# A change to a kernel

A Trainium2 kernel in raw Bass. Each change is traced through the code before it is run; then its result is given, and at the end why.

## The inputs

From the reference program:

~~~python
kernel_name = 'mk_recurrent_d2_jaxref_r8_1ae5a8'
~~~

The reference program's inputs, by name, type and shape:

~~~text
L0_attn_x: float32 [4, 1024, 256]
L0_attn_wq: float32 [256, 256]
L0_attn_wk: float32 [256, 256]
L0_attn_wv: float32 [256, 256]
L0_attn_wo: float32 [256, 256]
L0_ffn_w1: float32 [704, 256]
L0_ffn_w2: float32 [704, 256]
L0_ffn_w3: float32 [256, 704]
L1_attn_W_attn: float32 [256, 768]
L1_attn_b_attn: float32 [768]
L1_attn_W_proj: float32 [256, 256]
L1_attn_b_proj: float32 [256]
L1_ffn_w_gate: float32 [256, 1024]
L1_ffn_w_up: float32 [256, 1024]
L1_ffn_w_down: float32 [1024, 256]
~~~

## The kernel

This version passes the check below. Parts that the changes do not touch are left out, as marked.

~~~python
from contextlib import ExitStack
import concourse.bass as bass
from concourse import mybir
F32 = mybir.dt.float32
F32R = mybir.dt.float32r
BF16 = mybir.dt.bfloat16
ALU = mybir.AluOpType
ACT = mybir.ActivationFunctionType
AX = mybir.AxisListType
P = 128
BANK = 512
B, T, D = 4, 1024, 256
HEADS, DH = 16, 16
KI = D // P
TILES = T // P
HG = 4
GROUPS = HEADS // HG
# ... lines 18 to 23 left out
SPLITS = 96
# ... lines 25 to 32 left out
BASE = 512
# ... lines 34 to 37 left out
class SplitWeights:
    def __init__(self, nc, name, matrices):
# ... lines 40 to 45 left out
        self.high_done = nc.alloc_semaphore(f"{name}_high_done")
        self.low_done = nc.alloc_semaphore(f"{name}_low_done")
    def load(self, sp):
        for (dram, _, _, at, w), s in zip(self.pieces, self.loaded):
            sp.dma_start(self.raw[:, at:at + w], dram).then_inc(s, 16)
    def scalar(self, act):
        for (_, high, _, at, w), s in zip(self.pieces, self.loaded):
            act.wait_ge(s, 16)
            self.nc.scalar.activation(high, self.raw[:, at:at + w], ACT.Copy).then_inc(self.high_done, 1)
# ... lines 55 to 60 left out
    def vector(self, dve, i):
        _, high, low, at, w = self.pieces[i]
        dve.wait_ge(self.high_done, i + 1)
        self.nc.vector.tensor_tensor(low, self.raw[:, at:at + w], high.bitcast(F32),
                                     ALU.subtract).then_inc(self.low_done, 1)
    def ready(self, engine):
        engine.wait_ge(self.low_done, len(self.pieces))
class TernaryWeights:
# ... lines 69 to 87 left out
    def load(self, sp):
        raw = self.areas()[0]
        for (dram, _, at, w), s in zip(self.pieces, self.loaded):
            sp.dma_start(raw[:, at:at + w], dram).then_inc(s, 16)
# ... lines 92 to 120 left out
    def vector(self, dve, i):
        raw, second, _, _, above, below = self.areas()
        _, out, at, w = self.pieces[i]
        cols = slice(at, at + w)
        self.nc.vector.tensor_scalar(second[:, cols], raw[:, cols], below[:, i:i + 1], None,
                                     ALU.is_lt).then_inc(self.below_done, 1)
        dve.wait_ge(self.below_done, i + 1)
        self.nc.vector.scalar_tensor_tensor(out, raw[:, cols], above[:, i:i + 1], second[:, cols],
                                            ALU.is_gt, ALU.subtract).then_inc(self.parts_done, 1)
    def ready(self, engine):
        engine.wait_ge(self.parts_done, self.n)
def layer_norm(nc, dve, k, section, sems, bufs):
    x_loaded, bn_done, stats_done, rstd_done, xn_done, stood_alone, turned = sems
    x_in, xn, bn, mv, var_eps, rstd = bufs
    if section == 0:
        dve.wait_ge(x_loaded, BASE + (k + 1) * 16)
    if section < 2:
        for i in (2 * section, 2 * section + 1):
            nc.vector.bn_stats(bn[:, i], x_in[:, i]).then_inc(bn_done, 1)
# ... lines 140 to 149 left out
    if section >= 2:
        for i in (2 * section - 4, 2 * section - 3):
            ins = nc.vector.tensor_scalar(xn[:, i], x_in[:, i], mv[:, i, 0:1], rstd[:, i:i + 1],
                                          ALU.subtract, ALU.mult)
        if section == 3:
            ins.then_inc(xn_done, 1)
def ffn_pass(nc, known, layer, x_dram, g_dram, weights, w_up_parts, w_down_parts, consts):
# ... lines 157 to 159 left out
    BT = BANK // P
# ... lines 161 to 163 left out
    with ExitStack() as ctx:
# ... lines 165 to 170 left out
        x_in = sb("x_in", [P, BT, D], F32)
# ... lines 172 to 176 left out
        minus_half = sb("minus_half", [P, BT], F32)
        xT = [sb(f"xT{i}", [P, 2, KI, BANK], F32R) for i in range(2)]
        act_gate = sb("act_gate", [P, 2, BANK], F32)
        hid = sb("hid", [P, 2, NCH, BANK], F32)
        hT = [sb(f"hT{i}", [P, 2, NCH, BANK], F32R) for i in range(2)]
        sig = sb("sig", [P, 2, BANK], F32)
        g_out = sb("g_out", [P, BT, D], F32)
        if sparse:
            mag = sb("mag", [P, NCH, BANK], F32)
            beats = sb("beats", [P, 6, BANK], BF16)
            votes = sb("votes", [P, 4, BANK], BF16)
            half_votes = sb("half_votes", [P, 4, BANK], BF16)
        ps_up = ctx.enter_context(nc.psum_tensor(f"f{layer}_ps_up", [P, 4, BANK], F32))
        ps_xT = ctx.enter_context(nc.psum_tensor(f"f{layer}_ps_xT", [P, KI, BANK], F32))
        ps_down = ctx.enter_context(nc.psum_tensor(f"f{layer}_ps_down", [P, 2, BANK], F32))
        weights.raw = sb("raw", [P, weights.columns], F32)[:]
        weights.total = ps_down[:, 0]
        x_loaded, bn_done, stats_done, rstd_done, xn_done = (
            sem("x_loaded"), sem("bn_done"), sem("stats_done"), sem("rstd_done"), sem("xn_done"))
        half_set, stood_alone = sem("half_set"), sem("stood_alone")
        turned, xT_high, xT_ready = sem("turned"), sem("xT_high"), sem("xT_ready")
        gate_full, up_full, gate_taken, hid_done = sem("gate_full"), sem("up_full"), sem("gate_taken"), sem("hid_done")
        mag_done, beats_done, votes_done, kept = sem("mag_done"), sem("beats_done"), sem("votes_done"), sem("kept")
        high_done, low_done = sem("high_done"), sem("low_done")
        down_done, sig_done, g_done, g_stored = sem("down_done"), sem("sig_done"), sem("g_done"), sem("g_stored")
        block = ctx.enter_context(nc.Block())
        ident = consts[:, C_IDENT:C_IDENT + P]
        def n_par(half, m):
            return (half * NCH + m) % 2
        x_v = x_dram.rearrange("(k i p) d -> k p i d", i=BT, p=P)
        g_v = g_dram.rearrange("(k i p) d -> k p i d", i=BT, p=P)
        def rows(v, k):
            return v[bass.ds(k, 1)].rearrange("o p i d -> p (o i) d")
        def over_blocks(engine, periods):
            periods(0, 0, "first")
            with engine.Fori(0, BLOCKS // 2 - 1) as i:
                periods(i * 2 + 1, 1, "body")
                periods(i * 2 + 2, 0, "body")
# ... lines 215 to 220 stand in the diff
                sp.wait_ge(xn_done, BASE + k)
                sp.dma_start(x_in[:], rows(x_v, k)).then_inc(x_loaded, 16)
# ... lines 223 to 230 stand in the diff
                body(k)
                store(k - 3)
            store(BLOCKS - 3)
            store(BLOCKS - 2)
            store(BLOCKS - 1)
            sp.wait_ge(g_stored, BASE + 16 * BLOCKS)
        @block.gpsimd
        def _(pool):
            nc.gpsimd.memset(minus_half[:], -0.5).then_inc(half_set, 1)
            pool.wait_ge(half_set, BASE + 1)
            def inverse_deviation(k):
                pool.wait_ge(stats_done, BASE + k * 5 + 5)
                nc.gpsimd.tensor_tensor(rstd[:], var_eps[:], minus_half[:], ALU.pow).then_inc(rstd_done, 1)
            def low_parts(k, half):
                for m in range(NCH):
                    n = k * 2 * NCH + half * NCH + m
                    w = MEMB[half * NCH + m]
                    pool.wait_ge(high_done, BASE + n + 1)
                    nc.gpsimd.tensor_tensor(hT[1][0:w, half, m], hid[0:w, half, m], hT[0][0:w, half, m].bitcast(F32),
                                            ALU.subtract).then_inc(low_done, 1)
            def periods(k, odd, kind):
                if kind != "last":
                    inverse_deviation(k + 1)
                if kind != "first":
                    low_parts(k - 1, 1)
                low_parts(k, 0)
            inverse_deviation(0)
            over_blocks(pool, periods)
            low_parts(BLOCKS - 1, 1)
        @block.scalar
        def _(act):
            def take_xT(k, odd):
                for ki in range(KI):
                    act.wait_ge(turned, BASE + k * KI + ki + 1)
                    if ki == 0:
                        act.wait_ge(up_full, BASE + (k - 1) * 2 * NCH)
                    nc.scalar.activation(xT[0][:, odd, ki], ps_xT[:, ki], ACT.Copy).then_inc(xT_high, 1)
            def chunk_gate(k, half, m):
# ... lines 269 to 281 left out
            def high_part(k, half, m):
# ... lines 283 to 287 left out
                nc.scalar.activation(hT[0][0:w, half, m], hid[0:w, half, m], ACT.Copy).then_inc(high_done, 1)
# ... lines 289 to 316 left out
            weights.scalar(act)
# ... lines 318 to 322 left out
        ln_sems = (x_loaded, bn_done, stats_done, rstd_done, xn_done, stood_alone, turned)
        ln_bufs = (x_in, xn, bn, mv, var_eps, rstd)
        @block.vector
        def _(dve):
            def low_xT(k, odd):
                for ki in range(KI):
                    dve.wait_ge(xT_high, BASE + k * KI + ki + 1)
                    nc.vector.tensor_tensor(xT[1][:, odd, ki], ps_xT[:, ki], xT[0][:, odd, ki].bitcast(F32),
                                            ALU.subtract).then_inc(xT_ready, 1)
            def hidden(k, half, m):
# ... lines 333 to 336 left out
                dve.wait_ge(low_done, BASE + (k * 2 + half - 2) * NCH + m + 1)
                nc.vector.tensor_tensor(hid[0:w, half, m], ps_up[0:w, 2 * n_par(half, m) + 1],
                                        act_gate[0:w, n_par(half, m)], ALU.mult).then_inc(hid_done, 1)
            def two_of_four(k, half, section):
# ... lines 341 to 348 left out
                if section == 1:
                    dve.wait_ge(beats_done, BASE + q * 6 + 6)
                    first = [(0, 1, ALU.add), (3, 0, ALU.subtract), (5, 1, ALU.subtract), (2, 4, ALU.add)]
                    for c, (i, j, op) in enumerate(first):
                        nc.vector.tensor_tensor(half_votes[:, c], beats[:, i], beats[:, j], op).then_inc(votes_done, 1)
                if section == 2:
                    second = [(2, ALU.add), (4, ALU.add), (3, ALU.subtract), (5, ALU.add)]
# ... lines 356 to 386 left out
            weights.ones(dve)
            for m in range(4):
                layer_norm(nc, dve, 0, m, ln_sems, ln_bufs)
            weights.vector_begin(dve)
            low_xT(0, 0)
            for i in range(len(weights.pieces)):
                weights.vector(dve, i)
# ... lines 394 to 400 left out
        def _(pe):
# ... lines 402 to 423 left out
            def down(k, half):
                q = k * 2 + half
                pe.wait_ge(low_done, BASE + (q + 1) * NCH)
# ... lines 427 to 447 left out
            weights.tensor(pe)
            turn(0)
            weights.ready(pe)
# ... lines 451 to 453 left out
SLOTS = 48
LEAD = 18
LN_WORK = {(0, 19): ("aggregate", 0, 0), (1, 4): ("aggregate", 1, 0)}
# ... lines 457 to 474 left out
PART_SLOTS = ((23, 27, 31, 35), (17, 21, 25, 29))
# ... lines 476 to 484 left out
def paced():
# ... lines 486 to 490 left out
    load = [tile_width(tile) + 64 for tile in range(SLOTS)]
    scale = sum(load) / sum(map(sum, shares))
    beside, tile, done, share = [], 0, 0, 0
    for own, v_own in shares:
        here = []
        for upto in (share + own + v_own / 2, share + own + v_own):
            here.append([])
            while tile < SLOTS and done + load[(tile + LEAD) % SLOTS] / 2 <= upto * scale:
                done += load[(tile + LEAD) % SLOTS]
# ... lines 500 to 534 left out
PER = len(order_of("body"))
def attention_pass(nc, known, layer, x_dram, g_dram, out_dram, stack_dram, weights, w_parts, w_out_parts, gammas, consts,
# ... lines 537 to 539 left out
    HT = TILES // 2
# ... lines 541 to 543 left out
    with ExitStack() as ctx:
# ... lines 545 to 552 left out
        x_in = sb("x_in", [P, HT, D], F32)
# ... lines 554 to 559 left out
        qk = sb("qk", [P, 2, BANK], F32)
        rest = sb("rest", [P, 2, BANK], F32)
        parts = sb("parts", [P, 2, 3, T], BF16)
        q_stack = sb("q_stack", [P, HEADS, T], BF16)
        k_stack = sb("k_stack", [P, HEADS, T], BF16)
        v = sb("v", [P, TILES, HEADS, VW], F32)
# ... lines 566 to 578 left out
        x_old = sb("x_old", [P, 4, D], F32)
# ... lines 580 to 585 left out
        weights.raw = probs[:].rearrange("p n w -> p (n w)")[:, 0:weights.columns]
        weights.total = ps_exp[:, 0]
        x_loaded, bn_done, stats_done, rstd_done, xn_done = (
            sem("x_loaded"), sem("bn_done"), sem("stats_done"), sem("rstd_done"), sem("xn_done"))
        x_1_loaded = sem("x_1_loaded")
        const_set, dve_set, stood_alone = sem("const_set"), sem("dve_set"), sem("stood_alone")
        small_full = sem("small_full")
        xT_high, xT_ready = sem("xT_high"), sem("xT_ready")
        qk_ready, high_done, rest_done, mid_done, low_done = (
            sem("qk_ready"), sem("high_done"), sem("rest_done"), sem("mid_done"), sem("low_done"))
# ... lines 596 to 602 left out
        pv_turned, inverted, pair_done, turned_back = sem("pv_turned"), sem("inverted"), sem("pair_done"), sem("turned_back")
        attn_high, attn_ready = sem("attn_high"), sem("attn_ready")
        ends_loaded = [sem("ends_loaded_even"), sem("ends_loaded_odd")]
        out_stored = [sem("out_stored_even"), sem("out_stored_odd")]
        s_done, gated, x_added = sem("s_done"), sem("gated"), sem("x_added")
        block = ctx.enter_context(nc.Block())
        ident = consts[:, C_IDENT:C_IDENT + P]
        x_half = x_dram.rearrange("(k i p) d -> k p i d", i=HT, p=P)
        x_pair = x_dram.rearrange("(k i p) d -> k p i d", i=2, p=P)
        g_pair = g_dram.rearrange("(k i p) d -> k p i d", i=2, p=P)
        out_pair = out_dram.rearrange("(k i p) d -> k p i d", i=2, p=P)
        def rows(view, k):
            return view[bass.ds(k, 1)].rearrange("o p i d -> p (o i) d")
        def pair_of(buf, i):
            return buf[:, 2 * (i % 2):2 * (i % 2) + 2]
        def flat(ap):
            return ap.rearrange("p i d -> p (i d)")
        order = {"before": BEFORE, "first": order_of("first"), "body": order_of("body"),
                 "last": order_of("last"), "behind": OUTS}
        def small_count(kind, it, key):
            n = order[kind].index(key) + 1
            if kind == "before":
                return n
            n = n + len(BEFORE)
            if kind == "first":
                return n
            n = n + len(order["first"])
            if kind == "behind":
                return n + (B - 2) * PER + len(order["last"])
            return n + (it - 1) * PER
        def small_bank(kind, item):
            return (ps_pv if kind == "before" and BEFORE.index(item) % 2 else ps_small)[:, 0]
        def group_no(b, g):
            return b * GROUPS + g
        def step_no(b, g, s):
            return group_no(b, g) * len(STEPS) + s
        def width(t, j):
            start = max(j * P, t * BANK)
# ... lines 641 to 651 stand in the diff
            def store_parts(b, c):
                sp.wait_ge(low_done, BASE + (b * KI + c) * 4 + 4)
                sp.wait_ge(stack_loaded[c], BASE + b * 192)
                sp.dma_start(stack_dram[c].rearrange("q w p t -> p q w t"), parts[:]).then_inc(parts_stored, 16)
            def load_stack(b, c):
                sp.wait_ge(parts_stored, BASE + (b * KI + c + 1) * 16)
                sp.wait_ge(pv_done, BASE + step_no(b - 1, 2 * c + 1, len(STEPS) - 1) + 1)
                for s in range(SPLITS // DH):
                    for dst, w, which in ((q_stack, 0, Q_PARTS[s]), (k_stack, 1, K_PARTS[s])):
                        sp.dma_start(dst[s * DH:(s + 1) * DH, c * HC:(c + 1) * HC, :],
                                     stack_dram[c, w, which].rearrange("(h d) t -> d h t", d=DH)).then_inc(stack_loaded[c], 16)
            def load_max(b, g):
                if g == 0:
                    sp.wait_ge(const_set, BASE + CONSTS_SET)
                sp.wait_ge(maxT_ready, BASE + group_no(b, g) + 1)
                for h in range(HG):
                    sp.dma_start(q_stack[MAX_AT:P, g * HG + h, :],
                                 maxT[h * MAXROWS:(h + 1) * MAXROWS, :]).then_inc(maxT_loaded, 16)
            def load_ends(b, i):
                sp.wait_ge(out_stored[i % 2], BASE + (b * 2 + i // 2) * 16)
                sp.dma_start(pair_of(x_old, i), rows(x_pair, b * 4 + i)).then_inc(ends_loaded[i % 2], 16)
                sp.dma_start(pair_of(g_in, i), rows(g_pair, b * 4 + i)).then_inc(ends_loaded[i % 2], 16)
            def store_ends(b, i):
                sp.wait_ge(x_added, BASE + b * 4 + i + 1)
                sp.dma_start(rows(out_pair, b * 4 + i), pair_of(x_old, i)).then_inc(out_stored[i % 2], 16)
            def sequence(b, kind):
                more = kind != "last"
                if more:
                    load_x(b + 1, 0)
                if kind != "first":
                    load_stack(b, 1)
                    store_ends(b - 1, 2)
                    store_ends(b - 1, 3)
                else:
                    sp.wait_ge(xT_ready, BASE + 2 * KI)
                load_ends(b, 0)
                load_ends(b, 1)
                if more:
                    load_x(b + 1, 1)
                load_max(b, 1)
                if more:
                    store_parts(b + 1, 0)
                load_max(b, 2)
                if more:
                    load_stack(b + 1, 0)
                    store_parts(b + 1, 1)
                load_max(b, 3)
                store_ends(b, 0)
                if more:
                    load_max(b + 1, 0)
# ... lines 702 to 709 stand in the diff
            load_max(0, 0)
            sequence(0, "first")
            with sp.Fori(1, B - 1) as b:
                sequence(b, "body")
            sequence(B - 1, "last")
            store_ends(B - 1, 2)
# ... lines 716 to 721 stand in the diff
            pool.wait_ge(const_set, BASE + 1)
# ... lines 723 to 741 stand in the diff
                pool.wait_ge(exp_done, BASE + step_no(b, g, s) * HG + HG)
                pool.sem_inc(stood_alone, 1)
                block_ = probs[:, at:at + HG, 0:P]
                nc.gpsimd.affine_select(block_, block_, [[0, HG], [1, P]], ALU.is_ge, zero, base=0,
                                        channel_multiplier=-1).then_inc(masked, 1)
            def split_max(b, g):
                gn = group_no(b, g)
                pool.wait_ge(max_step, BASE + gn * 4 + 1)
                pool.wait_ge(maxT_ready, BASE + gn)
                pool.sem_inc(stood_alone, 1)
                top = max_parts[:].rearrange("p i h w -> p h i w")
                nc.gpsimd.tensor_copy(top[:, :, :, 0], max_tmp[:, 0]).then_inc(max_step, 1)
                pool.wait_ge(max_step, BASE + gn * 4 + 2)
                nc.gpsimd.tensor_tensor(max_tmp[:, 1], max_tmp[:, 0], top[:, :, :, 0], ALU.subtract).then_inc(max_step, 1)
                pool.wait_ge(max_step, BASE + gn * 4 + 3)
                pool.sem_inc(stood_alone, 1)
                nc.gpsimd.tensor_copy(top[:, :, :, 1], max_tmp[:, 1]).then_inc(max_step, 1)
                pool.wait_ge(max_step, BASE + gn * 4 + 4)
                nc.gpsimd.tensor_tensor(top[:, :, :, 2], max_tmp[:, 1], top[:, :, :, 1], ALU.subtract).then_inc(max_split, 1)
            def normalise(b, g, t):
                no = group_no(b, g) * 2 + t
                pool.wait_ge(inverted, BASE + no + 1)
                pool.wait_ge(turned_back, BASE + (b * KI + g // 2) * 2 + t - 1)
                nc.gpsimd.tensor_tensor(pair[:, t, :, g % 2], turned[:, :, 0:DH],
                                        inverse[:].unsqueeze(2).broadcast_to([P, BLKS, DH]),
                                        ALU.mult).then_inc(pair_done, 1)
            def low_attention(b, c, t):
                no = (b * KI + c) * 2 + t
                pool.wait_ge(attn_high, BASE + no + 1)
                cols = slice(t * BANK, (t + 1) * BANK)
                nc.gpsimd.tensor_tensor(attn[1][:, c, cols], attn_raw[:], attn[0][:, c, cols].bitcast(F32),
                                        ALU.subtract).then_inc(attn_ready, 1)
            def add(b, i):
                no = b * 4 + i
                pool.wait_ge(ends_loaded[i % 2], BASE + (b * 2 + i // 2 + 1) * 32)
                pool.wait_ge(s_done, BASE + no + 1)
                gate, new = flat(pair_of(g_in, i)), flat(pair_of(x_old, i))
                nc.gpsimd.tensor_tensor(gate, s_scaled[:, i % 2], gate, ALU.mult).then_inc(gated, 1)
                pool.wait_ge(gated, BASE + no + 1)
                nc.gpsimd.tensor_tensor(new, gate, new, ALU.add).then_inc(x_added, 1)
            def sequence(b, kind):
                at, last = small_work(kind), kind == "last"
                for g in range(GROUPS):
                    bg, gg = (b, g - 1) if g else (b - 1, GROUPS - 1)
                    for n in range(SLOTS):
                        item = at[g].get(n, ("",))
                        if not last and LN_WORK.get((g, n), ("",))[0] == "aggregate":
                            inverse_deviation(b + 1, LN_WORK[g, n][1])
                        if n == TURN_SLOT:
                            normalise(b, g, 0)
                        if n == TURN_SLOT - BEHIND and (g or kind != "first"):
# ... lines 793 to 801 stand in the diff
                            low_attention(bg, gg // 2, 1)
                        if n == SPLIT_MAX_SLOT and not (last and g == GROUPS - 1):
                            split_max(b + (g + 1) // GROUPS, (g + 1) % GROUPS)
                        if item[0] == "o":
                            add(owner(item, b), item[1])
                        if n % HG == HG - 1 and n // HG in DIAGONAL:
                            mask(b, g, n // HG)
            nc.gpsimd.memset(q_stack[SPLITS:P].bitcast(F32), 0.0).then_inc(const_set, 1)
            pool.wait_ge(const_set, BASE + 2)
            inverse_deviation(0, 0)
            inverse_deviation(0, 1)
# ... lines 813 to 823 stand in the diff
                sequence(b, "body")
            sequence(B - 1, "last")
            normalise(B - 1, GROUPS - 1, 1)
            low_attention(B - 1, 1, 1)
            for _, i in OUTS:
                add(B - 1, i)
        @block.scalar
        def _(act):
            def take_xT(sec, it, b, u, ki):
                act.wait_ge(small_full, BASE + small_count(sec, it, ("x", u, ki)))
                nc.scalar.activation(xT[0][:, ki, u * BANK:(u + 1) * BANK], small_bank(sec, ("x", u, ki)),
                                     ACT.Copy).then_inc(xT_high, 1)
            def take_qk(sec, it, b, what, c, u):
                n = (2 if what == "k" else 0) + u
                no = (b * KI + c) * 4 + n
                act.wait_ge(small_full, BASE + small_count(sec, it, (what, c, u)))
                act.wait_ge(rest_done, BASE + no - 1)
                scale, bias = 1.0, 0.0
                if what == "q":
                    scale = s_qscale if layer == 0 else DH ** -0.5
                if biased:
                    at = (S_QB if what == "q" else S_KB) + c
                    bias = small[:, at:at + 1]
                src = small_bank(sec, (what, c, u))
                nc.scalar.activation(qk[:, n % 2], src, ACT.Identity, scale=scale, bias=bias).then_inc(qk_ready, 1)
                w, cols = n // 2, slice((n % 2) * BANK, (n % 2 + 1) * BANK)
                act.wait_ge(parts_stored, BASE + (b * KI + c) * 16)
                act.wait_ge(qk_ready, BASE + no + 1)
                nc.scalar.activation(parts[:, w, 0, cols], src, ACT.Identity, scale=scale,
                                     bias=bias).then_inc(high_done, 1)
            def middle_part(b, c, n):
                no = (b * KI + c) * 4 + n
                w, cols = n // 2, slice((n % 2) * BANK, (n % 2 + 1) * BANK)
                act.wait_ge(rest_done, BASE + no + 1)
                nc.scalar.activation(parts[:, w, 1, cols], rest[:, n % 2], ACT.Copy).then_inc(mid_done, 1)
            def take_v(sec, it, b, c, u):
                act.wait_ge(small_full, BASE + small_count(sec, it, ("v", c, u)))
                act.wait_ge(pv_done, BASE + step_no(b - 1, 2 * c + 1, len(STEPS) - 1) + 1)
                act.wait_ge(const_set, BASE + CONSTS_SET)
# ... lines 863 to 874 left out
            def exponential(b, g, n):
                s, h = n // HG, n % HG
                no = step_no(b, g, s) * HG + h
                _, w = width(*STEPS[s])
                act.wait_ge(exp_full, BASE + no + 1)
                act.wait_ge(pv_done, BASE + step_no(b, g, s) + 1 - RP // HG)
                nc.scalar.activation(probs[:, n % RP, 0:w], ps_exp[:, n % NE, 0:w], ACT.Exp).then_inc(exp_done, 1)
            def sequence(b, kind):
                at, last = small_work(kind), kind == "last"
                for g in range(GROUPS):
                    for n in range(SLOTS):
# ... lines 886 to 888 left out
                        if g in (1, 2) and n in PART_SLOTS[g - 1] and not last:
                            middle_part(b + 1, g - 1, PART_SLOTS[g - 1].index(n))
# ... lines 891 to 897 left out
            def small_item(sec, it, key, b):
# ... lines 899 to 901 left out
                elif kind in "qk":
# ... lines 903 to 907 left out
            weights.scalar(act)
            for key in BEFORE:
                small_item("before", 0, key, 0)
                if key[0] in "qk":
                    middle_part(0, key[1], (2 if key[0] == "k" else 0) + key[2])
            sequence(0, "first")
            with act.Fori(1, B - 1) as b:
                sequence(b, "body")
# ... lines 916 to 918 left out
        def _(dve):
            nc.vector.memset(mask_add[:, 0:BANK - P], 0.0).then_inc(dve_set, 1)
            nc.vector.tensor_copy(mask_add[:, BANK - P:BANK], consts[:, C_MAXMASK:C_MAXMASK + P]).then_inc(dve_set, 1)
            nc.vector.tensor_copy(ident_b[:], ident).then_inc(dve_set, 1)
            nc.vector.memset(max_in[:], LOWEST).then_inc(dve_set, 1)
            dve.wait_ge(dve_set, BASE + 4)
            weights.ones(dve)
            def statistics(b, u, i, x_half=x_in, loaded=None):
                if i == 0:
                    dve.wait_ge(*(loaded or (x_loaded, BASE + (b * 2 + u) * 16)))
                nc.vector.bn_stats(bn[:, i], x_half[:, i]).then_inc(bn_done, 1)
            def aggregate(b, u):
                no = b * 2 + u
                dve.wait_ge(bn_done, BASE + no * 4 + 4)
# ... lines 933 to 935 left out
                dve.wait_ge(stats_done, BASE + no * 5 + 4)
                nc.vector.tensor_scalar(var_eps[:], mv[:, :, 1], EPS_LN, None, ALU.add).then_inc(stats_done, 1)
            def norm(b, u, i, x_half=x_in):
                if i == 0:
                    dve.wait_ge(rstd_done, BASE + b * 2 + u + 1)
                ins = nc.vector.tensor_scalar(x_half[:, i], x_half[:, i], mv[:, i, 0:1], rstd[:, i:i + 1],
                                              ALU.subtract, ALU.mult)
                if i == HT - 1:
                    ins.then_inc(xn_done, 1)
            def low_xT(sec, it, b, u, ki):
                no = (b * 2 + u) * KI + ki
                dve.wait_ge(xT_high, BASE + no + 1)
                cols = slice(u * BANK, (u + 1) * BANK)
                nc.vector.tensor_tensor(xT[1][:, ki, cols], small_bank(sec, ("x", u, ki)), xT[0][:, ki, cols].bitcast(F32),
                                        ALU.subtract).then_inc(xT_ready, 1)
# ... lines 951 to 959 left out
            def maximum(b, g, tile):
                no = group_no(b, g) * SLOTS + tile
# ... lines 962 to 965 left out
                dve.wait_ge(max_full, BASE + no + 1)
# ... lines 967 to 982 left out
            def turn(b, g, t):
                no = group_no(b, g) * 2 + t
                dve.wait_ge(pv_done, BASE + step_no(b, g, 3 if t == 0 else 11) + 1)
                dve.wait_ge(pair_done, BASE + no)
                nc.vector.transpose(turned[:].rearrange("p k c -> p (k c)"), ps_pv[:, 0]).then_inc(pv_turned, 1)
                dve.wait_ge(pv_turned, BASE + no + 1)
# ... lines 989 to 993 left out
            def scale_out(sec, it, b, i):
                no = b * 4 + i
                dve.wait_ge(small_full, BASE + small_count(sec, it, ("o", i)))
                dve.wait_ge(gated, BASE + no - 1)
# ... lines 998 to 1012 left out
                elif kind == "o":
                    scale_out(sec, it, b, key[1])
            def sequence(b, kind):
                at, last = small_work(kind), kind == "last"
                for g in range(GROUPS):
                    bg, gg = (b, g - 1) if g else (b - 1, GROUPS - 1)
                    for n in range(SLOTS):
                        if n in at[g]:
                            small_item(kind, b, at[g][n], owner(at[g][n], b))
                        if not last and (g, n) in LN_WORK:
                            what, u, i = LN_WORK[g, n]
                            if what == "statistics":
                                statistics(b + 1, u, i)
                            elif what == "aggregate":
                                aggregate(b + 1, u)
                            else:
                                norm(b + 1, u, i)
                        if n == TURN_SLOT:
                            turn(b, g, 0)
                        if n == BACK_SLOT and g % 2:
                            turn_back(b, g // 2, 0)
                        if n == TURN_SLOT - BEHIND and (g or kind != "first"):
                            turn(bg, gg, 1)
                        if n == BACK_SLOT - BEHIND and (g == 2 or (g == 0 and kind != "first")):
                            turn_back(bg, gg // 2, 1)
                        for ahead, mg, tile in lead_tiles(g, n, 0) + lead_tiles(g, n, 1):
                            if last and ahead:
                                continue
                            maximum(b + ahead, mg, tile)
                            if tile == SLOTS - 1:
                                negate_max(b + ahead, mg)
            for u, x_half in enumerate((x_in, x_old)):
                for i in range(HT):
                    statistics(0, u, i, x_half, ((x_loaded, x_1_loaded)[u], BASE + 16))
                aggregate(0, u)
                for i in range(HT):
                    norm(0, u, i, x_half)
            weights.vector_begin(dve)
            for n, (_, u, ki) in enumerate(NORM):
# ... lines 1052 to 1058 stand in the diff
                maximum(0, 0, tile)
            negate_max(0, 0)
            for tile in range(LEAD):
                maximum(0, 1, tile)
            sequence(0, "first")
            with dve.Fori(1, B - 1) as b:
                sequence(b, "body")
            sequence(B - 1, "last")
            turn(B - 1, GROUPS - 1, 1)
            turn_back(B - 1, 1, 1)
            for _, i in OUTS:
                scale_out("behind", B - 1, B - 1, i)
        @block.tensor
        def _(pe):
            def taken(item, b):
                kind = item[0]
                if kind == "x":
                    return xT_ready, (b * 2 + item[1]) * KI + item[2] + 1
                if kind in "qk":
                    return high_done, (b * KI + item[1]) * 4 + (2 if kind == "k" else 0) + item[2] + 1
                if kind == "v":
                    return v_ready, (b * KI + item[1]) * 2 + item[2] + 1
                if kind == "m":
                    return maxT_ready, group_no(b, item[1]) + 1
                return s_done, b * 4 + item[1] + 1
            def project(out, b, what, c, u):
                pe.wait_ge(xT_ready, BASE + (b + 1) * 2 * KI)
                for ki in range(KI):
                    for n, (wp, xp) in enumerate(passes):
                        ins = nc.tensor.matmul(out, w_parts[wp][:, "qk".index(what), ki, c * P:(c + 1) * P],
                                               xT[xp][:, ki, u * BANK:(u + 1) * BANK],
                                               start=(ki == 0 and n == 0), stop=(ki == KI - 1 and n == len(passes) - 1))
                ins.then_inc(small_full, 1)
            def values(out, c, u):
                for i in range(HT):
                    tile = slice((u * HT + i) * P, (u * HT + i + 1) * P)
                    for ki in range(KI):
                        for n, (wp, xp) in enumerate(passes):
                            ins = nc.tensor.matmul(out[:, i * P:(i + 1) * P], xT[xp][:, ki, tile],
# ... lines 1098 to 1101 left out
            def turn_x(out, b, u, ki, x_half=x_in):
                pe.wait_ge(xn_done, BASE + b * 2 + u + 1)
                for i in range(HT):
                    ins = nc.tensor.transpose(out[:, i * P:(i + 1) * P], x_half[:, i, ki * P:(ki + 1) * P], ident)
# ... lines 1106 to 1113 left out
            def project_out(out, b, i):
                pe.wait_ge(attn_ready, BASE + (b * KI + KI - 1) * 2 + i // 2 + 1)
                for j in range(2):
                    tile = slice((2 * i + j) * P, (2 * i + j + 1) * P)
# ... lines 1118 to 1123 left out
            def small_item(item, b, before, section="body"):
# ... lines 1125 to 1129 left out
                if kind == "x":
                    turn_x(out, b, item[1], item[2], x_old if item[1] and section == "before" else x_in)
                elif kind in "qk":
# ... lines 1133 to 1139 left out
            def max_tile(b, g, tile):
                no = group_no(b, g) * SLOTS + tile
# ... lines 1142 to 1146 left out
                pe.wait_ge(max_taken, BASE + no - NM + 1)
                nc.tensor.matmul(ps_max[:, tile % NM, 0:w], q_stack[0:MAX_AT, head, i * P:(i + 1) * P],
                                 k_stack[0:MAX_AT, head, piece * BANK:piece * BANK + w],
                                 start=True, stop=True).then_inc(max_full, 1)
            def scores(b, g, n):
# ... lines 1152 to 1155 left out
                no = step_no(b, g, s) * HG + h
                if n == 0:
                    pe.wait_ge(maxT_loaded, BASE + (group_no(b, g) + 1) * 64)
                pe.wait_ge(exp_done, BASE + no - NE + 1)
                nc.tensor.matmul(ps_exp[:, n % NE, 0:w], k_stack[:, head, j * P:(j + 1) * P],
                                 q_stack[:, head, q0:q0 + w], start=True, stop=True).then_inc(exp_full, 1)
            def weigh(b, g, s):
# ... lines 1163 to 1165 left out
                if s in DIAGONAL:
                    pe.wait_ge(masked, BASE + group_no(b, g) * len(DIAGONAL) + DIAGONAL.index(s) + 1)
                else:
                    pe.wait_ge(exp_done, BASE + step_no(b, g, s) * HG + HG)
                if first:
                    pe.wait_ge(pv_turned, BASE + group_no(b, g) * 2 + t)
                    if t == 0:
                        pe.wait_ge(v_ready, BASE + (b * KI + g // 2 + 1) * 2)
                for h in range(HG):
                    ins = nc.tensor.matmul(ps_pv[h * VW:(h + 1) * VW, 0, q0 - t * BANK:q0 - t * BANK + w],
                                           v[:, j, g * HG + h], probs[:, (s * HG + h) % RP, 0:w],
                                           start=first, stop=last)
                ins.then_inc(pv_done, 1)
            def sequence(b, kind):
                at, last = small_work(kind), kind == "last"
                before = [(("m", 0), b)]
                for g in range(GROUPS):
                    for n in range(SLOTS):
                        if n in at[g]:
                            item = at[g][n]
                            small_item(item, owner(item, b), before)
                            before = [(item, owner(item, b))]
                        scores(b, g, n)
                        for part in range(2):
                            if part and weighed_at(n) is not None:
                                s = weighed_at(n)
                                if s >= 0:
                                    weigh(b, g, s)
                                elif g:
                                    weigh(b, g - 1, len(STEPS) + s)
                                elif kind != "first":
                                    weigh(b - 1, GROUPS - 1, len(STEPS) + s)
                            for ahead, mg, tile in lead_tiles(g, n, part):
                                if not (last and ahead):
                                    max_tile(b + ahead, mg, tile)
            pe.wait_ge(dve_set, BASE + 4)
            weights.tensor(pe)
            for n, item in enumerate(BEFORE[:-1]):
                if n == len(NORM):
# ... lines 1205 to 1211 stand in the diff
            for tile in range(LEAD):
                max_tile(0, 1, tile)
            sequence(0, "first")
            with pe.Fori(1, B - 1) as b:
                sequence(b, "body")
            sequence(B - 1, "last")
            for n in range(WEIGH_LAG // HG, -1, -1):
                weigh(B - 1, GROUPS - 1, len(STEPS) - 1 - n)
            before = [(("o", 1), B - 1)]
            for item in OUTS:
                small_item(item, B - 1, before)
                before = [(item, B - 1)]
def build(nc, x, consts_dram, small_dram, a0_w, a0_wo, f0_up, f0_down, a1_w, a1_wo, f1_up, f1_down, out):
    known = {}
    g_dram = nc.dram_tensor("gate", [B * T, D], F32).ap()
    x1_dram = nc.dram_tensor("x_after_layer_0", [B * T, D], F32).ap()
    stack_dram = nc.dram_tensor("qk_parts", [KI, 2, 3, P, T], BF16).ap()
    with ExitStack() as ctx:
        consts = ctx.enter_context(nc.sbuf_tensor("consts", [P, C_END], F32))
        small = ctx.enter_context(nc.sbuf_tensor("small", [P, S_END], F32))
        gammas = ctx.enter_context(nc.sbuf_tensor("gammas", [P, 9], F32))
        with ExitStack() as c0:
            loaded = nc.alloc_semaphore("consts_loaded")
            bias_scaled = nc.alloc_semaphore("bias_scaled")
            block = c0.enter_context(nc.Block())
            @block.sync
            def _(sp):
                sp.dma_start(consts[:], consts_dram).then_inc(loaded, 16)
                sp.dma_start(small[:], small_dram).then_inc(loaded, 16)
            @block.vector
            def _(dve):
                dve.wait_ge(loaded, 32)
                q_bias = small[:, S_QB:S_QB + KI]
                nc.vector.tensor_scalar(q_bias, q_bias, DH ** -0.5, None, ALU.mult).then_inc(bias_scaled, 1)
                dve.wait_ge(bias_scaled, 1)
        with ExitStack() as c0:
            up = c0.enter_context(nc.sbuf_tensor("f0_up", [P, 2, KI, 6, P], F32R))
            down = c0.enter_context(nc.sbuf_tensor("f0_down", [P, 6, D], F32R))
# ... lines 1250 to 1252 left out
            weights = TernaryWeights(nc, "f0w", [(f0_up[:, 0:wide], wide, flat_up[:, 0]),
# ... lines 1254 to 1256 left out
            ffn_pass(nc, known, 0, x, g_dram, weights, [up], [down], consts)
        with ExitStack() as c0:
# ... lines 1259 to 1262 left out
            weights = TernaryWeights(nc, "a0w", [(a0_w[:, i * wide:(i + 1) * wide], wide, flat_w[:, i]) for i in range(3)]
                                     + [(a0_wo, wide, wo[:].rearrange("p c d -> p (c d)"))],
                                     1e-5, 0.0, D * D, gammas, 0, scaled=True)
            attention_pass(nc, known, 0, x, g_dram, x1_dram, stack_dram, weights, [w], [wo], gammas, consts, small,
# ... lines 1267 to 1272 left out
        with ExitStack() as c0:
# ... lines 1274 to 1277 left out
            weights = SplitWeights(nc, "f1w", [(f1_up, 2 * KI * 8 * P, *flat_up), (f1_down, 8 * D, *flat_down)])
            ffn_pass(nc, known, 1, x1_dram, g_dram, weights, up, down, consts)
        with ExitStack() as c0:
# ... lines 1281 to 1284 left out
            weights = SplitWeights(nc, "a1w", [(a1_w, 3 * KI * D, *flat_w), (a1_wo, KI * D, *flat_wo)])
            attention_pass(nc, known, 1, x1_dram, g_dram, out, stack_dram, weights, w, wo, gammas, consts, small, None)
def laid_out(inputs):
# ... lines 1288 to 1313 left out
    def rows(a):
        return np.ascontiguousarray(a.reshape(P, -1))
    return {
        "x": f["L0_attn_x"].reshape(B * T, D), "consts": consts, "small": small,
        "a0_w": rows(thirds([f[f"L0_attn_w{n}"].T for n in "qkv"])), "a0_wo": rows(out_rows(f["L0_attn_wo"].T)),
        "f0_up": rows(f0), "f0_down": rows(f0d),
        "a1_w": rows(thirds([wa[:, i * D:(i + 1) * D] for i in range(3)])), "a1_wo": rows(out_rows(f["L1_attn_W_proj"])),
        "f1_up": rows(f1), "f1_down": rows(f1d),
# ... lines 1322 to 1337 left out
~~~

## The check

Each version is built for the chip and then run in the instruction-level simulator with its race detector on. The run must end, and the outputs must be finite and agree with the reference within bounds. A version can fail by a data race, a semaphore race, a deadlock, NaN or inf, wrong values, a read of memory that it has not written, or a refusal by the build. The simulator fills memory that was never written with NaN and refuses most reads of bytes that still belong to an earlier tile.

## Change 1, to the kernel above

~~~diff
--- before.py
+++ after.py
@@ -215,6 +215,8 @@
             periods(BLOCKS - 1, 1, "last")
         @block.sync
         def _(sp):
+            sp.dma_start(x_in[:], rows(x_v, 0)).then_inc(x_loaded, 16)
+            weights.load(sp)
             for s in counts:
                 sp.sem_inc(s, BASE)
             def body(k):
@@ -223,8 +225,6 @@
             def store(k):
                 sp.wait_ge(g_done, BASE + k * 2 + 2)
                 sp.dma_start(rows(g_v, k), g_out[:]).then_inc(g_stored, 16)
-            body(0)
-            weights.load(sp)
             body(1)
             body(2)
             with sp.Fori(3, BLOCKS) as k:
@@ -641,11 +641,11 @@
             return start, (t + 1) * BANK - start
         @block.sync
         def _(sp):
+            sp.dma_start(x_in[:], rows(x_half, 0)).then_inc(x_loaded, 16)
+            sp.dma_start(x_old[:], rows(x_half, 1)).then_inc(x_1_loaded, 16)
+            weights.load(sp)
             for s in counts:
                 sp.sem_inc(s, BASE)
-            def load_first_x():
-                sp.dma_start(x_in[:], rows(x_half, 0)).then_inc(x_loaded, 16)
-                sp.dma_start(x_old[:], rows(x_half, 1)).then_inc(x_1_loaded, 16)
             def load_x(b, u):
                 sp.wait_ge(xT_ready, BASE + (b * 2 + u) * KI)
                 sp.dma_start(x_in[:], rows(x_half, b * 2 + u)).then_inc(x_loaded, 16)
@@ -702,8 +702,6 @@
                 store_ends(b, 1)
                 load_ends(b, 2)
                 load_ends(b, 3)
-            load_first_x()
-            weights.load(sp)
             for c in range(KI):
                 store_parts(0, c)
                 load_stack(0, c)
@@ -716,6 +714,18 @@
             store_ends(B - 1, 3)
             sp.wait_ge(out_stored[0], BASE + B * 32)
             sp.wait_ge(out_stored[1], BASE + B * 32)
+        def rest_of(engine, b, c, n):
+            no = (b * KI + c) * 4 + n
+            w, cols = n // 2, slice((n % 2) * BANK, (n % 2 + 1) * BANK)
+            engine.wait_ge(high_done, BASE + no + 1)
+            engine.wait_ge(low_done, BASE + no - 1)
+            engine.tensor_tensor(rest[:, n % 2], qk[:, n % 2], parts[:, w, 0, cols], ALU.subtract).then_inc(rest_done, 1)
+        def low_part(engine, b, c, n):
+            no = (b * KI + c) * 4 + n
+            w, cols = n // 2, slice((n % 2) * BANK, (n % 2 + 1) * BANK)
+            engine.wait_ge(mid_done, BASE + no + 1)
+            engine.tensor_tensor(parts[:, w, 2, cols], rest[:, n % 2], parts[:, w, 1, cols],
+                                 ALU.subtract).then_inc(low_done, 1)
         @block.gpsimd
         def _(pool):
             nc.gpsimd.memset(minus_half[:], -0.5).then_inc(const_set, 1)
@@ -723,19 +733,6 @@
             def inverse_deviation(b, u):
                 pool.wait_ge(stats_done, BASE + (b * 2 + u) * 5 + 5)
                 nc.gpsimd.tensor_tensor(rstd[:], var_eps[:], minus_half[:], ALU.pow).then_inc(rstd_done, 1)
-            def rest_of(b, c, n):
-                no = (b * KI + c) * 4 + n
-                w, cols = n // 2, slice((n % 2) * BANK, (n % 2 + 1) * BANK)
-                pool.wait_ge(high_done, BASE + no + 1)
-                pool.wait_ge(low_done, BASE + no - 1)
-                nc.gpsimd.tensor_tensor(rest[:, n % 2], qk[:, n % 2], parts[:, w, 0, cols],
-                                        ALU.subtract).then_inc(rest_done, 1)
-            def low_part(b, c, n):
-                no = (b * KI + c) * 4 + n
-                w, cols = n // 2, slice((n % 2) * BANK, (n % 2 + 1) * BANK)
-                pool.wait_ge(mid_done, BASE + no + 1)
-                nc.gpsimd.tensor_tensor(parts[:, w, 2, cols], rest[:, n % 2], parts[:, w, 1, cols],
-                                        ALU.subtract).then_inc(low_done, 1)
             zero = pool.to_reg(0.0)
             def mask(b, g, s):
                 at = s * HG % RP
@@ -793,9 +790,9 @@
                             normalise(bg, gg, 1)
                         if item[0] in ("q", "k"):
                             what, c, u = item
-                            rest_of(b + 1, c, (2 if what == "k" else 0) + u)
+                            rest_of(pool, b + 1, c, (2 if what == "k" else 0) + u)
                         if g in (1, 2) and n in PART_SLOTS[g - 1] and not last:
-                            low_part(b + 1, g - 1, PART_SLOTS[g - 1].index(n))
+                            low_part(pool, b + 1, g - 1, PART_SLOTS[g - 1].index(n))
                         if n == HIGH_SLOT and g % 2:
                             low_attention(b, g // 2, 0)
                         if n == HIGH_SLOT - BEHIND and (g == 2 or (g == 0 and kind != "first")):
@@ -813,11 +810,8 @@
             nc.gpsimd.memset(v[:], 1.0).then_inc(const_set, 1)
             pool.wait_ge(rstd_done, BASE + 2)
             pool.wait_ge(const_set, BASE + 3)
-            nc.gpsimd.memset(k_stack[SPLITS:P, :HEADS // 2], 1.0).then_inc(const_set, 1)
+            nc.gpsimd.memset(k_stack[SPLITS:P], 1.0).then_inc(const_set, 1)
             pool.wait_ge(const_set, BASE + 4)
-            for n in range(2 * 4):
-                rest_of(0, n // 4, n % 4)
-                low_part(0, n // 4, n % 4)
             split_max(0, 0)
             sequence(0, "first")
             with pool.Fori(1, B - 1) as b:
@@ -1052,7 +1046,9 @@
                 low_xT("before", 0, 0, u, ki)
                 if n < len(weights.pieces):
                     weights.vector(dve, n)
-            nc.vector.memset(k_stack[SPLITS:P, HEADS // 2:], 1.0).then_inc(dve_set, 1)
+            for n in range(2 * 4):
+                rest_of(dve, 0, n // 4, n % 4)
+                low_part(dve, 0, n // 4, n % 4)
             for key in VALUES[0]:
                 small_item("before", 0, key, 0)
             for tile in range(SLOTS):
@@ -1205,7 +1201,6 @@
                     weights.ready(pe)
                 small_item(item, 0, [(BEFORE[n - 2], 0)] if n >= 2 else [], "before")
             pe.wait_ge(const_set, BASE + CONSTS_SET)
-            pe.wait_ge(dve_set, BASE + 5)
             for tile in range(SLOTS):
                 max_tile(0, 0, tile)
             small_item(BEFORE[-1], 0, [(BEFORE[-3], 0)], "before")
~~~

### Trace

**Step 1. The diff by hunk.**
- H1 (ffn SP): the load of block 0 into `x_in` and `weights.load(sp)` move ahead of `sp.sem_inc(s, BASE)`; `body(0)` goes, with its wait `xn_done >= BASE + 0`.
- H2, H3 (attention SP): the `x_in`, `x_old` and weight loads move ahead of the `sem_inc` loop; `load_first_x` goes.
- H4, H5: `rest_of` and `low_part` move out of the GpSimd block and take an `engine`. They touch `rest`, `qk`, `parts`, `high_done`, `low_done`, `mid_done`, `rest_done`.
- H6: the GpSimd calls pass `pool`.
- H7: the GpSimd `memset` of `k_stack` covers all 16 heads of partitions 96 to 127; the batch 0 loop of eight leaves GpSimd.
- H8: the VectorE memset of the upper heads, fifth on `dve_set`, goes; VectorE gets the loop of eight.
- H9: TensorE drops `dve_set >= BASE + 5`.

**Step 2. H1: can a wait on `x_loaded` pass early?** BASE is 512. The first wait is `x_loaded, BASE + (k + 1) * 16`, so 528 at k=0. Before it only +512 (SP) and +16 (DMA) can arrive, and 528 needs both in either order. The next +16 comes from `body(1)`, behind `xn_done >= 513`; that count follows the first normalisation, which follows the 528 wait. At k=2 the value needed is 560, again the whole sum. The weight semaphores are waited with `act.wait_ge(s, 16)`, without BASE, and each piece has its own. No partial DMA count is accepted anywhere here.

**Step 3. H1: what did the wait in `body(0)` guard?** `xn_done >= 512` was met by SP's own `sem_inc`, so it ordered nothing against another engine. `x_in` has no reader earlier in this block. Layer 1 reads `x1_dram`, whose writer ends with `out_stored` waits at `BASE + B * 32` for both parities, so those DMAs had landed. How semaphores are made or cleared between passes is in left-out lines.

**Step 4. H2, H3.** `x_loaded` and `x_1_loaded` are each waited at `BASE + 16`, again 512 plus 16. The following `load_x(1, 0)` waits `xT_ready >= BASE + 4`, after batch 0 is normalised and turned. `x_old` is rewritten by `load_ends(0, 0)` only after `sp.wait_ge(xT_ready, BASE + 2 * KI)`, which is 516. The weight area was loaded third before the change and is third now. SP blocks on nothing ahead of its `sem_inc` instructions, so every other engine still gets its BASE.

**Step 5. H4: names and operands.** `rest`, `qk` and `parts` live in the enclosing function and are made before the blocks. The block arguments already serve as instruction builders, as in `sp.dma_start`. VectorE would read fp32 `qk` and bf16 `parts`, both starting at partition 0 in SBUF, and write fp32 `rest` or bf16 `parts`, also SBUF. The Trainium skill's Vector page warns of hangs where two SBUF inputs start in different quadrants; these start in one. Its arithmetic is fp32 internally, so the subtraction keeps its precision.

**Step 6. H8: the eight on VectorE, run by hand.**
n=0: wait `high_done >= 513`, `low_done >= 511`; write `rest[0]`; `rest_done` 513. ScalarE's `middle_part` waits 513, raises `mid_done` to 513; `low_part(0)` then makes `low_done` 513.
n=2: `low_done >= 513` says `low_part(0)` has finished with `rest[0]`.
n=4 (c=1): ScalarE waits `parts_stored >= 528` before overwriting `parts`; SP's `store_parts(0, 0)` waits `low_done >= 516`, reached by n=3.
n=7: `low_done` 520, which releases `store_parts(0, 1)`.
Same-engine hazard: `low_part(n)` reads what VectorE just wrote in `rest_of(n)`. The Vector page warns that its drain does not make a read after write safe. Here the path `rest_done`, ScalarE, `mid_done` carries completion, so the semaphore chain covers it.

**Step 7. Two engines increment `rest_done` and `low_done`: can a wait be met by the wrong one?** GpSimd starts at no=8 with `high_done >= 521`. ScalarE raises that only after `parts_stored >= BASE + 32`, which needs `store_parts(0, 1)`, which needs `low_done >= 520`. All eight VectorE increments of both counts precede GpSimd's first. `rest_of(8)` rewriting `rest[0]` also follows `low_part(6)`. At no=9, `low_done >= 520` is the VectorE total. Later batches are GpSimd alone, to the last at b+1 = 3.

**Step 8. Deadlock through VectorE's new position?** Before the loop it finishes four `low_xT` and every weight piece (four ternary or two split, within four `NORM` trips). Projections need `xT_ready >= BASE + 4` and `weights.ready`, both supplied. Projection n also waits for BEFORE[n-2] to be taken. If a value item handled by VectorE stood ahead of a c=1 projection, VectorE would wait on `high_done` while TensorE waited on `v_ready`. The definition of BEFORE and the VectorE value branch are left out. The printed lines fit values after the projections: the sequence starts with `(("m", 0), b)` as the previous item, and the first `weigh` protects `ps_pv` by `v_ready`. This stays the open risk, not a finding.

**Step 9. H7, H9: constants.** GpSimd raises `const_set` four times: `minus_half`, `q_stack`, `v`, `k_stack`; the number is unchanged. TensorE still waits `const_set, BASE + CONSTS_SET` ahead of `max_tile`, and that memset now writes the upper heads too. The value of CONSTS_SET is not printed, but the fourth increment already stood for the lower heads, which group 0 needs. No printed wait wants a fifth `dve_set`; the others ask for `BASE + 4`. `load_stack` writes partitions 0 to 95, disjoint from the memset.

**Step 10. What left GpSimd.** With its loop, GpSimd loses waits on `high_done`, `low_done` and `mid_done`. Next is `split_max(0, 0)`, which waits `max_step >= BASE + 1`; it touches `max_tmp` and `max_parts`, not `parts`. `mask` waits `exp_done`. Nothing there leaned on the lost waits.

**Step 11. Weighing.** No fault follows from the printed lines. The riskiest access is VectorE's write of `rest` and `parts` beside GpSimd's later ones, closed by `act.wait_ge(parts_stored, BASE + (b * KI + c) * 16)`. The remaining doubt is a deadlock if values come before late projections in BEFORE. The forecast is a pass.

Verdict before the run: it passes the check (chance of passing: 82 in 100).

### Result

The version failed with a data race.

~~~text
RaceCondition: Single-core race (core 0)
WRITE(a1_v) without proper synchronization with prior op WRITE(a1_v) which is Pool instruction #473, but this WRITE is only synchronized with Pool instructions through #472.
Prior Instruction I-16265 :  PL Memset out=[dt.float32@a1_v_set:[[4096, 128], [1, 4096]]] mode=Const constant=1065353216  update:S[att_const_set]++1
Current Instruction I-20245 : DVE TensorTensor wait:S[att_pv_done]>=488 out=[dt.float32@a1_v_set:[[4096, 128], [32, 8], [1, 16]]] in=[dt.float32@a1_ps_small_set:[[512, 128], [1, 128]], dt.float32@small_set+4:[[516, 128], [1, 128]]] op=AluOpType.add 
~~~

## Trying a fix

The prior WRITE is Pool #473, the memset of `v` with constant 1.0; the current WRITE is VectorE's biased value result. Its `pv_done` wait of 488 is 512 - 24, so b=0, c=0: already met. VectorE knows Pool only through #472, likely `inverse_deviation(0, 1)`, by `rstd_done`. Before the change Pool ran `rest_of` behind `const_set >= BASE + 3`; its `rest_done` reached VectorE through ScalarE's `take_qk` or `middle_part` and the projections. Moving the batch 0 loop to VectorE cut that path. A repair must order the third `const_set` increment before VectorE's first value. One wait ahead of the `VALUES[0]` loop does so for every later value too. ScalarE's `take_v` and TensorE already wait for `CONSTS_SET`, and `load_max` gets it from SP.

~~~diff
--- before.py
+++ after.py
@@ -1050,4 +1050,5 @@
                 rest_of(dve, 0, n // 4, n % 4)
                 low_part(dve, 0, n // 4, n % 4)
+            dve.wait_ge(const_set, BASE + 3)
             for key in VALUES[0]:
                 small_item("before", 0, key, 0)
~~~

Count 3 is exactly `minus_half`, `q_stack` and `v`, and Pool issues the fourth increment only after its own wait for 3, so that one cannot stand in for an earlier one. Pool needs only the batch 0 statistics before the memset, which VectorE has already given, so no deadlock arises. The left-out value branch and some other ordering that leaned on Pool's loop remain the risk. A pass is likely. Chance of passing: 87 in 100.

The patched version passed the check.

The run confirms that ordering VectorE's first value after the `v` memset removes the reported race; it was not run on a chip. The patch cures the fault and keeps every part of change 1. VectorE can now stand still until Pool's third `const_set` increment. The path through "ScalarE's `take_qk` or `middle_part` and the projections" rests partly on left-out lines. The wait could also stand before the loop of eight.

## Why change 1 failed

The rule comes from the message and from the Trainium skill's architecture overview: engines run in parallel, and unsynchronised access to the same memory is a real hazard. Before the change, each `rest_done` raised by Pool's loop implied a finished memset of `v`, so VectorE needed no wait of its own. On a chip a late memset could replace values by 1.0 (not run).

The trace in hindsight. Step 10 stopped short. Its sentence "Nothing there leaned on the lost waits." holds for GpSimd's own later work. It asked only what GpSimd needed, not what other engines had gained from the `rest_done` increments that GpSimd issued.

Step 9 counted the `v` memset among the four `const_set` increments, but followed only TensorE's wait and the `k_stack` heads, and never asked how a writer of `v` waits for it.

The code offered a clue: ScalarE's `take_v` carries `act.wait_ge(const_set, BASE + CONSTS_SET)`, while the printed VectorE lines before `for key in VALUES[0]:` hold no wait on `const_set`. Tracing `rest_done` from Pool through ScalarE's `high_done` would have shown the lost link.

Step 11 inherited the gap of step 10: it placed the riskiest access in `rest` and `parts`, not in `v`, and its forecast of a pass was wrong. Step 8's deadlock doubt was not what the run met, and the patched version ran to its end. The counts in steps 6 and 7 hold, but they cover `rest` and `parts`, not `v`.

To carry over. When work that increments a semaphore moves to another engine, list the waits that stood before it on the old engine, and check which buffers other engines reached safely only because those increments implied those waits.
